# A change to a kernel

A Trainium2 kernel in raw Bass. Each change is traced through the code before it is run; then its result is given, and at the end why.

## The inputs

The reference program's inputs, by name, type and shape:

~~~text
L0_attn_hidden_states: float32 [8, 512, 128]
L0_attn_Wq: float32 [128, 128]
L0_attn_bq: float32 [128]
L0_attn_Wk: float32 [128, 128]
L0_attn_bk: float32 [128]
L0_attn_Wv: float32 [128, 128]
L0_attn_bv: float32 [128]
L0_attn_Wo: float32 [128, 128]
L0_attn_bo: float32 [128]
L0_attn_lambda_q1: float32 [16]
L0_attn_lambda_k1: float32 [16]
L0_attn_lambda_q2: float32 [16]
L0_attn_lambda_k2: float32 [16]
L0_attn_ln_w: float32 [128]
L0_attn_ln_b: float32 [128]
L0_ffn_W1: float32 [8, 128, 512]
L0_ffn_b1: float32 [8, 512]
L0_ffn_W2: float32 [8, 512, 128]
L0_ffn_b2: float32 [8, 128]
~~~

## The kernel

This version passes the check below. Parts that the changes do not touch are left out, as marked.

~~~python
import concourse.bass as bass
from concourse import mybir
from contextlib import ExitStack
F32 = mybir.dt.float32
BF16 = mybir.dt.bfloat16
I32 = mybir.dt.int32
ALU = mybir.AluOpType
ACT = mybir.ActivationFunctionType
AX = mybir.AxisListType
P = 128
B, S, D = 8, 512, 128
HEADS, HD = 8, 16
HALF = HEADS // 2
C = S // P
NT = B * C
EXP = 8
FF = 4 * D
FC = FF // P
FT = NT + (EXP * (P - 1)) // P
LAM_INIT = 0.8
OUT_SCALE = 1.0 - LAM_INIT
EPS = 1e-5
SCALE = 1.0 / HD ** 0.5
PARTS = 3
Q_PART = [0, 1, 2, 0, 1, 0]
K_PART = [0, 0, 0, 1, 1, 2]
MAX_ROW = len(Q_PART) * HD
KROWS = MAX_ROW + PARTS
VW = 32
STK = 3
PR = 8
T_W1, T_B1, T_B2 = 0, FF, FF + FC
TW = FF + FC + D
PW = 2 * TW - D
LAG = 24
LN_GROUPS = ((0, 1), (1, 3), (3, 6), (6, 8))
POOL_NORM = (6, 7)
STATS_AT = (-60, -59, -58, -57, -56, -55, -54, -52)
SHIFT_AT = (-58.5, -56.5, -51.5, -50)
NORM_AT = (-58, -56.4, -55.2, -48, -47.9, -47.8, -49, -48.9)
FOLD_QK_AT = -57.95
QKV_AT = (-57.9, 4, 40, 72, 104, 136, 168, 186)
PEELED = (0,)
PROJECT_AT = ((-55.9, -55.6),)
PEEL_AT = (((-55.5, -55.3), (-55.4, -55.25)),)
STACK_AT = (((-55.58, -55.45, -55.28), (-55.57, -55.35, -55.2)),)
B2_AT = -48.5
ROUTE_AT = (-47, -46, -40.5)
TOKENS_AT = -45
ROWS_AT = (-44, -43.9, -43.8, -43.7)
INVERT_AT = -40
W2_AT = -47.2
B1_AT = -46.5
W1_LAST_AT = -47.6
SMALL_AT = -47.4
ONES_AT = -47.1
FFN_FIRST = 6.0
FFN_PACE = 6.0
H1, D0, D1 = 1.01, 3.3, 3.85
TT = 1.5
EXP_OFF, PV_OFF = 0.2, 3.5
Z_SLACK = 4
FOLD_AT = 9
TANH, GATE = 0.7, 1.7
GATE_SCALE = 0.25
LOAD_Y_AT = 242.6
FINISH_AT = (256.5, 258.5, 260.5, 262.5, 264.5, 266.5, 271.5)
PREPARE_AT = 273
HALVES = 2
ROW_GROUPS = 4
RING = 3
DRAIN = NT * HEADS - LAG
ACT_TILES = 4
WB = 3
XS = 3
YB = 2
def schedule():
    steps = []
    def at(time, *step):
        steps.append((time, len(steps), step))
    for b in range(B):
# ... lines 82 to 117 left out
    for g in range(len(LN_GROUPS)):
        at(SHIFT_AT[g], "shift", g)
    at(FOLD_QK_AT, "fold_qk")
    at(W2_AT, "load_w2")
    at(ONES_AT, "ones")
    at(W1_LAST_AT, "load_w1_last")
    at(SMALL_AT, "load_small")
    for i in range(2):
        at(B2_AT + 0.01 * i, "b2", i)
    at(FOLD_AT, "fold")
    at(FOLD_AT + 5.1, "bias_o")
    at(B1_AT, "b1")
    for i in range(3):
        at(ROUTE_AT[i], "route", i)
    at(TOKENS_AT, "tokens")
    for q in range(ROW_GROUPS):
        at(ROWS_AT[q], "rows", q)
    at(INVERT_AT, "invert")
    t = FFN_FIRST
    for f in range(FT):
        at(t - 6, "load_tile", f)
        at(t - TT, "turn_tile", f)
# ... lines 140 to 153 left out
def gated_attention_moe(nc, x, wq, bq, wk, bk, wv, bv, wo, bo, lq1, lk1, lq2, lk2,
                        ln_w, ln_b, w1, b1, w2, b2, out):
    steps = schedule()
    uses, fills = {}, {}
    for s in steps:
        if s == ("route", 1) or s[0] in ("invert", "transpose_x", "project", "values", "turn_max", "turn_o", "turn_z",
                                         "project_o", "bias_o", "b1", "b2", "peel", "turn_tile", "down_first", "hidden"):
            uses[s] = len(set(uses.values()))
        elif s[0] == "down":
            uses[s] = uses[("down_first", s[1])]
# ... lines 164 to 167 left out
    xn_rows = nc.dram_tensor("xn_rows", (NT * P + 1, D), F32, kind="Internal").ap()
    y_rows = nc.dram_tensor("y_rows", (NT * P + 1 + FT, D), F32, kind="Internal").ap()
    ctx = ExitStack()
    with ctx:
        def sb(name, shape, dt=F32):
            return ctx.enter_context(nc.sbuf_tensor(name, shape, dt))
        def bank(name):
            return ctx.enter_context(nc.psum_tensor(name, [P, 512], F32))
        def sem(name):
            return ctx.enter_context(nc.semaphore(name))
        ident = sb("ident", [P, P])
        before = sb("before", [P, P])
        ones = sb("ones", [P, P])
        iota_bf = sb("iota_bf", [P, P], BF16)
        row_of = sb("row_of", [P, 1])
        iota = sb("iota", [P, 40])
# ... lines 184 to 204 left out
        table = sb("table", [P, (EXP + 1) * TW])
# ... lines 206 to 214 left out
        parts = sb("parts", [P, 2, PARTS, S], BF16)
        rest = sb("rest", [P, 2, S])
        qs = sb("qs", [P, STK, HEADS, S], BF16)
# ... lines 218 to 224 left out
        minus_bf = sb("minus_bf", [P, P], BF16)
        ones_bf = sb("ones_bf", [PARTS, S], BF16)
        b1_rows = sb("b1_rows", [EXP * FC, P])
        probs = sb("probs", [P, PR, S])
        b2_rows = probs[0:2, 0:2, :].rearrange("p a n -> p (a n)")
        oT = sb("oT", [P, 2, S])
        inv_sum = sb("inv_sum", [P, C * HALF])
        attn = sb("attn", [P, 2, C, D])
# ... lines 233 to 248 left out
        tile_base = sb("tile_base", [P, EXP])
# ... lines 250 to 252 left out
        texp_f = sb("texp_f", [P, FT])
        texp = sb("texp", [P, FT], I32)
# ... lines 255 to 258 left out
        pair = sb("pair", [P, WB, PW])
# ... lines 260 to 264 left out
        cmp = work[:, 0:512]
# ... lines 266 to 278 left out
        slot_tile = work[:, 2000:2000 + NT // 2].bitcast(BF16)
        iota_i = work[:, 1280:1280 + P].bitcast(I32)
        row_of_i = work[:, 1408:1409].bitcast(I32)
        flat_pair = pair[:, :, :].rearrange("p a w -> p (a w)")
        at_row = flat_pair[:, 0:NT * P // 2].bitcast(BF16).rearrange("p (t r) -> p t r", r=P)
        token = (flat_pair[:, NT * P // 2:NT * P // 2 + NT * FT].bitcast(BF16)
                 .rearrange("p (t k f) -> p t k f", k=2, f=FT))
        y_sb = sb("y_sb", [P, YB, D])
        tanh = sb("tanh", [P, D])
        score_bank = [bank("score0"), bank("score1")]
        exp_bank = [bank("exp0"), bank("exp1")]
# ... lines 290 to 298 left out
        w2_loaded = sem("w2_loaded")
        shift_ready = sem("shift_ready")
        b1_loaded = sem("b1_loaded")
        b2_loaded = sem("b2_loaded")
# ... lines 303 to 310 left out
        table_ready = sem("table_ready")
# ... lines 312 to 316 left out
        shared_filled = sem("shared_filled")
# ... lines 318 to 323 left out
        stacked = [sem(f"stacked{i}") for i in range(STK)]
# ... lines 325 to 328 left out
        max_split = sem("max_split")
        max_turned = sem("max_turned")
        max_stacked = sem("max_stacked")
        b1_ready = sem("b1_ready")
        ones_stacked = sem("ones_stacked")
        exp_filled = sem("exp_filled")
        exp_done = sem("exp_done")
# ... lines 336 to 345 left out
        at_row_ready = sem("at_row_ready")
        token_ready = sem("token_ready")
        slots_split = sem("slots_split")
        inverse_ready = sem("inverse_ready")
# ... lines 350 to 352 left out
        texp_ready = sem("texp_ready")
# ... lines 354 to 357 left out
        y_ready = sem("y_ready")
# ... lines 359 to 367 left out
        block = ctx.enter_context(nc.Block())
        def row(ap):
            return ap.rearrange("(a n) -> a n", a=1)
        SMALL = 6
        def tokens_of(s):
            b, half = s[1:]
            pieces = HALVES if b == B - 1 else 1
            return C // pieces * half, C // pieces
        @block.sync
        def _(sp):
            def load_x(b):
                sp.dma_start(xin[:, C * b:C * b + C, :], x_v[b]).then_inc(x_loaded[b], 16)
            for b in range(B):
# ... lines 381 to 383 left out
                pick = slice(EXP // 2 * half, EXP // 2 * (half + 1))
                sp.dma_start(tab[:, pick, T_W1:T_W1 + FF],
                             w1[pick].rearrange("e d n -> d e n")).then_inc(expert_loaded, 16)
            for i, e in ((0, 0), (1, 1)):
                sp.dma_start(b2_rows[i:i + 1, 0:(EXP - e) * D], b2[e:EXP].rearrange("(a e) d -> a (e d)", a=1)).then_inc(b2_loaded, 16)
            sp.dma_start(b2_rows[1:2, (EXP - 1) * D:EXP * D], b2[0:1]).then_inc(b2_loaded, 16)
            sp.dma_start(b1_rows[:, :], b1.rearrange("e (c p) -> (e c) p", p=P)).then_inc(b1_loaded, 16)
            sp.wait_ge(dve_consts, 1)
            sp.dma_start(xn_rows[0:1, :], zeros[0:1, 0:D]).then_inc(xn_stored, 16)
            def stack(queue, b, j):
                i, half = divmod(j, 2)
                dst, order = ((qs, Q_PART), (ks, K_PART))[i]
                for blk in range(3 * half, 3 * half + 3):
                    queue.dma_start(dst[blk:MAX_ROW:len(Q_PART), b % STK, :, :],
                                    parts[:, i, order[blk], :]).then_inc(stacked[b % STK], 16)
            for s in steps:
                kind = s[0]
                if kind == "stack":
                    b, j = s[1:]
                    sp.wait_ge(low_ready, 2 * b + j // 2 + 1)
                    if b >= STK:
                        sp.wait_ge(exp_done, 32 * (b - STK + 1))
                    stack(sp, b, j)
                elif kind == "stack_part":
                    b, i, k = s[1:]
                    sp.wait_ge((high_ready, mid_ready, low_ready)[k], 2 * b + i + 1)
                    dst, order = ((qs, Q_PART), (ks, K_PART))[i]
                    for blk in range(len(order)):
                        if order[blk] == k:
                            sp.dma_start(dst[blk:MAX_ROW:len(Q_PART), b % STK, :, :],
                                         parts[:, i, k, :]).then_inc(stacked[b % STK], 16)
                elif kind == "load_w1_last":
                    sp.dma_start(tab[:, EXP, T_W1:T_W1 + FF], w1[0]).then_inc(expert_loaded, 16)
                elif kind == "load_small":
                    sp.dma_start(lams[:, 0, :], row(lq1).to_broadcast([P, HD])).then_inc(lam_dots, 16)
                    sp.dma_start(lams[:, 1, :], row(lq2).to_broadcast([P, HD])).then_inc(lam_dots, 16)
                    sp.dma_start(lams[:, 2, :], row(lk1).to_broadcast([P, HD])).then_inc(lam_dots, 16)
                    sp.dma_start(lams[:, 3, :], row(lk2).to_broadcast([P, HD])).then_inc(lam_dots, 16)
                    sp.dma_start(wv_sb[:, :], wv).then_inc(small_loaded, 16)
                    sp.dma_start(bv_sb[:, :], row(bv).to_broadcast([P, D])).then_inc(small_loaded, 16)
                    sp.dma_start(wo_sb[:, :], wo).then_inc(small_loaded, 16)
                    sp.dma_start(bo_sb[:, :], row(bo).to_broadcast([P, D])).then_inc(small_loaded, 16)
# ... lines 426 to 443 left out
                elif kind == "load_tile":
                    f = s[1]
                    if f == 0:
                        sp.wait_ge(texp_ready, 1)
                        sp.wait_ge(inverse_ready, 1)
                        sp.wait_ge(expert_loaded, 16 * 3)
                        sp.wait_ge(table_ready, 2)
                        sp.wait_ge(b1_ready, 1)
                    if f >= WB:
                        sp.wait_ge(y_ready, f - WB + 1)
                    e = sp.value_load(texp[0:1, f:f + 1], min_val=0, max_val=EXP - 1)
                    sp.dma_start(pair[:, f % WB, :], table[:, bass.ds(e * TW, PW)]).then_inc(pair_loaded[f % WB], 16)
                elif kind == "load_y":
                    for i in range(YB):
                        sp.wait_ge(y_stored[i], 16 * len(range(i, FT, YB)))
                    for b in range(B):
                        sp.dma_start(yg[:, C * b:C * b + C, :], by_token[1][:, C * b:C * b + C, :]).then_inc(y_loaded[b], 16)
# ... lines 461 to 476 left out
        def _(pool):
            chain = [0]
            def link(ins):
                chain[0] += 1
                ins.then_inc(pool_chain, 1)
                pool.wait_ge(pool_chain, chain[0])
# ... lines 483 to 497 left out
            for s in steps:
# ... lines 499 to 513 left out
                elif kind == "load_tile":
# ... lines 515 to 518 left out
                    if f >= XS:
                        pool.wait_ge(xsT_ready, f - XS + 1)
                    pool.indirect_dma_start(
                        xs[:, f % XS, :], None, xn_rows,
                        bass.IndirectOffsetOnAxis(ap=inverse[:, f:f + 1], axis=0)).then_inc(tile_loaded[f % XS], 16)
                elif kind == "split":
                    b, i = s[1:]
                    n = 2 * b + i
                    pool.wait_ge(rest_ready, n + 1 - 2 * len(PEELED))
                    pool.wait_ge(stacked[(b - 1) % STK], 12 * 16 * ((b - 1) // STK + 1))
                    g.tensor_copy(parts[:, i, 1, :], rest[:, i, :]).then_inc(mid_ready, 1)
                    pool.wait_ge(mid_ready, n + 1)
                    g.tensor_tensor(parts[:, i, 2, :], rest[:, i, :], parts[:, i, 1, :],
                                    ALU.subtract).then_inc(low_ready, 1)
                elif kind == "norm_o":
                    b = s[1]
                    pool.wait_ge(stats_o_ready, b + 1)
                    if b >= 1:
                        pool.wait_ge(z_ready, b)
                    link(g.tensor_scalar(var_eps_o[:, :], mv_o[:, :, 1], EPS, None, ALU.add))
                    g.tensor_tensor(rstd_o[:, :], var_eps_o[:, :], neg_half[:, 0:C], ALU.pow).then_inc(rstd_o_ready, 1)
                elif kind == "store_tile":
                    f = s[1]
                    if f == 0:
                        pool.wait_ge(y_row_ready, 1)
                    pool.wait_ge(gate_ready, f + 1)
                    pool.indirect_dma_start(
                        y_rows, bass.IndirectOffsetOnAxis(ap=y_row[:, f:f + 1], axis=0),
                        y_sb[:, f % YB, :], None).then_inc(y_stored[f % YB], 16)
        @block.scalar
        def _(act):
            a = nc.scalar
            act.dma_start(wq_sb[:, :], wq).then_inc(qk_loaded, 16)
            act.dma_start(wk_sb[:, :], wk).then_inc(qk_loaded, 16)
            for i, vec in enumerate((bq, bk)):
                act.dma_start(qk_bias[:, i:i + 1], vec.rearrange("(h d) -> d h", d=HD),
                              allow_slow_non_contiguous=True).then_inc(qk_bias_loaded, 16)
            w2_tab = w2_sb[:, :].rearrange("p (e c n) -> p e c n", c=FC, n=D)
            for s in steps:
                kind = s[0]
                shared = ring[uses[s] % RING] if s in uses else None
                if kind == "fold_qk":
                    act.wait_ge(qk_loaded, 16 * 2)
                    for i, w in enumerate((wq_sb, wk_sb)):
                        last = a.activation(wqk[:, i, :].rearrange("p (d h) -> p h d", d=HD),
                                            w[:, :].rearrange("p (h d) -> p h d", d=HD), ACT.Copy)
                    last.then_inc(qk_folded, 1)
                elif kind == "load_w2":
                    for e in range(EXP):
                        act.dma_start(w2_tab[:, e, :, :],
                                      w2[e].rearrange("(c p) n -> p c n", p=P)).then_inc(w2_loaded, 16)
                    act.dma_start(w2_tab[:, EXP, :, :],
                                  w2[0].rearrange("(c p) n -> p c n", p=P)).then_inc(w2_loaded, 16)
                elif kind == "b2":
                    i = s[1]
                    act.wait_ge(shared_filled, fills[s])
                    tab = table[:, :].rearrange("p (e w) -> p e w", e=EXP + 1)
                    a.activation(tab[:, FC * i:FC * (i + 1), T_B2:T_B2 + D],
                                 shared[:, :].rearrange("p (e d) -> p e d", d=D), ACT.Copy).then_inc(table_ready, 1)
                elif kind == "transpose_x" and s[1] in PEELED:
                    act.wait_ge(shared_filled, fills[s])
                    a.activation(xT[:, s[1], :], shared[:, :], ACT.Copy).then_inc(xT_ready, 1)
                elif kind == "norm" and s[1] not in POOL_NORM:
                    b = s[1]
                    act.wait_ge(shift_ready, 1 + [b >= end for _, end in LN_GROUPS].index(False))
                    for t in range(C * b, C * b + C):
                        last = a.activation(xn[:, t, :], xin[:, t, :], ACT.Identity,
                                            bias=shift[:, t:t + 1], scale=rstd[:, t:t + 1])
                    last.then_inc(xn_ready[b], 1)
                elif kind == "fold":
                    act.wait_ge(lam_dots, 65)
                    a.activation(lam_exp[:, :], lam_dot[:, :], ACT.Exp).then_inc(lam_exps, 1)
                elif kind == "project":
                    b, i = s[1:]
                    act.wait_ge(shared_filled, fills[s])
                    if b == 0:
                        act.wait_ge(qk_bias_loaded, 16 * 2)
                    if b >= 1:
                        act.wait_ge(stacked[(b - 1) % STK], 12 * 16 * ((b - 1) // STK + 1))
                    a.activation(parts[:, i, 0, :], shared[:, :], ACT.Identity,
                                 bias=qk_bias[:, i:i + 1]).then_inc(high_ready, 1)
                elif kind == "peel":
                    b, i, k = s[1:]
                    act.wait_ge(shared_filled, fills[s])
                    a.activation(parts[:, i, k, :], shared[:, :], ACT.Identity,
                                 bias=qk_bias[:, i:i + 1]).then_inc((mid_ready, low_ready)[k - 1], 1)
                elif kind == "exp":
                    n = s[1]
                    act.wait_ge(exp_filled, n + 1)
                    if n >= PR:
                        act.wait_ge(pv_done, (n - PR) // 4 + 1)
                    a.activation(probs[:, n % PR, :], exp_banks[n][:, :], ACT.Exp,
                                 scale=SCALE).then_inc(exp_done, 1)
                elif kind == "copy_o":
                    grp = s[1]
                    act.wait_ge(pv_done, 4 * grp + 4)
                    if grp >= 2:
                        act.wait_ge(shared_filled, fills[("turn_o", grp - 2)])
                    a.activation(oT[:, grp % 2, :], pv_bank[:, :], ACT.Copy).then_inc(o_copied, 1)
                elif kind == "turn_z":
# ... lines 619 to 641 left out
        def _(dve):
            v = nc.vector
            chain = [0]
            def link(ins):
                chain[0] += 1
                ins.then_inc(dve_chain, 1)
                dve.wait_ge(dve_chain, chain[0])
# ... lines 649 to 668 left out
            def count_groups():
                dve.wait_ge(iota_ready, 1)
                two = cmp[:, 0:2 * NT].rearrange("p (t k) -> p t k", k=2)
                link(v.tensor_tensor(two, xin[:, :, 0:2], rstd[:, :].unsqueeze(2).to_broadcast([P, NT, 2]), ALU.mult))
                link(v.tensor_tensor(two, two, shift[:, :].unsqueeze(2).to_broadcast([P, NT, 2]), ALU.add))
                link(v.tensor_tensor(v01[:, :], two[:, :, 0], two[:, :, 1], ALU.add))
                link(v.scalar_tensor_tensor(v_abs[:, :], v01[:, :], -1.0, v01[:, :], ALU.mult, ALU.max))
                link(v.tensor_copy(whole_i, v_abs[:, :]))
                v.tensor_scalar(sign[:, :], v01[:, :], 0.0, 2.0, ALU.is_ge, ALU.mult)
                link(v.tensor_copy(n_abs[:, :], whole_i))
                link(v.tensor_tensor(over, n_abs[:, :], v_abs[:, :], ALU.is_gt))
                link(v.tensor_tensor(n_abs[:, :], n_abs[:, :], over, ALU.subtract))
                link(v.scalar_tensor_tensor(h[:, :], sign[:, :], -1.0, n_abs[:, :], ALU.add, ALU.mult))
                link(v.tensor_copy(whole_i, h[:, :]))
                link(v.tensor_scalar(whole_i, whole_i, EXP - 1, None, ALU.bitwise_and))
                link(v.tensor_copy(h[:, :], whole_i))
                link(v.tensor_tensor(onehot[:, :, :], h[:, :].unsqueeze(1).to_broadcast([P, EXP, NT]),
                                     iota[:, 0:EXP].unsqueeze(2).to_broadcast([P, EXP, NT]), ALU.is_equal))
                v.tensor_reduce(count[:, :], onehot[:, :, :], AX.X, ALU.add).then_inc(count_ready, 1)
                flat = work[:, 768:1024]
                link(v.tensor_tensor_scan(flat, work[:, 512:768], zeros,
                                          0.0, ALU.add, ALU.add))
                v.tensor_tensor(seen[:, :, :], seen[:, :, :], onehot[:, :, :], ALU.subtract).then_inc(seen_ready, 1)
            def make_slots(fill, shared):
                dve.wait_ge(shared_filled, fill)
                link(v.tensor_scalar(tile_base[:, :], shared[:, EXP:2 * EXP], P - 1.0, None, ALU.add))
                link(v.tensor_copy(full_i, tile_base[:, :]))
                link(v.tensor_scalar(full_i, full_i, 7, None, ALU.logical_shift_right))
                link(v.tensor_copy(tiles_of[:, :], full_i))
                link(v.tensor_tensor_scan(tile_end[:, :], tiles_of[:, :], zeros[:, 0:EXP], 0.0, ALU.add, ALU.add))
                link(v.tensor_tensor(tile_base[:, :], tile_end[:, :], tiles_of[:, :], ALU.subtract))
                v.scalar_tensor_tensor(base[:, :], tile_base[:, :], float(P), shared[:, 0:EXP],
                                       ALU.mult, ALU.add).then_inc(counts_read, 1)
                dve.wait_ge(counts_read, 1)
                dve.wait_ge(seen_ready, 1)
                link(v.tensor_tensor(base[:, :], base[:, :], seen[:, :, 0], ALU.subtract))
                link(v.tensor_tensor(seen[:, :, :], seen[:, :, :],
                                     base[:, :].unsqueeze(2).to_broadcast([P, EXP, NT]), ALU.add))
                link(v.tensor_tensor(seen[:, :, :], seen[:, :, :], onehot[:, :, :], ALU.mult))
                link(v.tensor_reduce(slot_f[:, :], seen[:, :, :].rearrange("p e t -> p t e"), AX.X, ALU.add))
                v.tensor_copy(slot[:, :], slot_f[:, :]).then_inc(slots_ready, 1)
                dve.wait_ge(slots_ready, 1)
                v.tensor_scalar(slot_row_i, slot[:, :], P - 1, None, ALU.bitwise_and)
                link(v.tensor_scalar(slot_tile_i, slot[:, :], 7, None, ALU.logical_shift_right))
                v.tensor_copy(slot_row, slot_row_i)
                v.tensor_copy(slot_tile, slot_tile_i).then_inc(slots_split, 1)
            def find_tokens():
                dve.wait_ge(slots_split, 1)
                link(v.tensor_tensor(in_tile, slot_tile.unsqueeze(2).to_broadcast([P, NT, FT]),
                                     iota_bf[:, 0:FT].unsqueeze(1).to_broadcast([P, NT, FT]), ALU.is_equal))
                v.tensor_tensor(token[:, :, 0, :], in_tile,
                                iota_bf[:, 1:NT + 1].unsqueeze(2).to_broadcast([P, NT, FT]), ALU.mult)
                v.tensor_scalar(token[:, :, 1, :], in_tile, row_of[:, 0:1], None, ALU.mult).then_inc(token_ready, 1)
            def find_rows(q):
                for t in range(NT // ROW_GROUPS * q, NT // ROW_GROUPS * (q + 1)):
                    last = v.tensor_scalar(at_row[:, t, :], iota_bf[:, :], slot_row[:, t:t + 1], None, ALU.is_equal)
                last.then_inc(at_row_ready, 1)
            def tile_experts():
                c1 = cmp[:, 0:FT * (EXP - 1)].rearrange("p (f e) -> p f e", e=EXP - 1)
                link(v.tensor_tensor(c1, iota[:, 0:FT].unsqueeze(2).to_broadcast([P, FT, EXP - 1]),
                                     tile_base[:, 1:EXP].unsqueeze(1).to_broadcast([P, FT, EXP - 1]), ALU.is_ge))
                link(v.tensor_reduce(texp_f[:, :], c1, AX.X, ALU.add))
                v.tensor_copy(texp[:, :], texp_f[:, :]).then_inc(texp_ready, 1)
            for s in steps:
                kind = s[0]
                shared = ring[uses[s] % RING] if s in uses else None
# ... lines 735 to 783 left out
                elif kind == "split_max":
# ... lines 785 to 793 left out
                    link(v.tensor_copy(part[1], max_rest[:, g2, :]))
                    v.tensor_tensor(part[2], max_rest[:, g2, :], part[1], ALU.subtract).then_inc(max_split, 1)
                elif kind == "turn_max":
                    grp = s[1]
                    dve.wait_ge(shared_filled, fills[s])
                    if grp >= 2:
                        dve.wait_ge(max_stacked, 16 * (grp - 1))
                    v.tensor_copy(max_rows[:, grp % 2, :], shared[0:PARTS * 16, 0:P // 2].bitcast(BF16)).then_inc(max_turned, 1)
                elif kind == "b1":
                    dve.wait_ge(shared_filled, fills[s])
                    tab = table[:, :].rearrange("p (e w) -> p e w", e=EXP + 1)
                    rows = shared[:, 0:EXP * FC].rearrange("p (e c) -> p e c", c=FC)
                    v.tensor_copy(tab[:, 0:EXP, T_B1:T_B1 + FC], rows)
                    v.tensor_copy(tab[:, EXP, T_B1:T_B1 + FC], rows[:, 0, :]).then_inc(b1_ready, 1)
                elif kind == "turn_o":
                    grp = s[1]
                    b, g2 = divmod(grp, 2)
                    dve.wait_ge(shared_filled, fills[s])
                    if grp >= 4:
                        dve.wait_ge(z_ready, b - 1)
# ... lines 814 to 870 left out
                elif kind == "invert":
                    dve.wait_ge(shared_filled, fills[s])
                    link(v.tensor_reduce(inverse_f[:, :], shared[:, 0:2 * FT].rearrange("p (k f) -> p f k", k=2),
                                         AX.X, ALU.add))
                    v.tensor_copy(inverse[:, :], inverse_f[:, :]).then_inc(inverse_ready, 1)
                    link(v.tensor_scalar(spare[:, :], inverse_f[:, :], 0.0, None, ALU.is_equal))
                    link(v.scalar_tensor_tensor(spare_f[:, :], iota[:, 0:FT], float(NT * P + 1), spare[:, :],
                                                ALU.add, ALU.mult))
                    v.tensor_tensor(y_row[:, :], inverse_f[:, :], spare_f[:, :], ALU.add).then_inc(y_row_ready, 1)
                elif kind == "route":
                    if s[1] == 0:
                        count_groups()
                    elif s[1] == 1:
                        make_slots(fills[s], shared)
                    else:
                        tile_experts()
                elif kind == "turn_tile":
                    f = s[1]
                    dve.wait_ge(shared_filled, fills[s])
                    if f >= 2:
                        dve.wait_ge(shared_filled, fills[("hidden", f - 2, 1)])
                    v.tensor_copy(xsT[:, f % 2, :], shared[:, 0:P]).then_inc(xsT_ready, 1)
                elif kind == "hidden" and s[2] == 1 and s[1] >= ACT_TILES:
# ... lines 894 to 931 left out
        def _(pe):
            t = nc.tensor
            def free(use):
                if use >= RING:
                    pe.wait_ge(*reader[use - RING])
            reader = {}
            for s, use in uses.items():
                kind = s[0]
                reader[use] = {
                    "transpose_x": lambda: (xT_ready, s[1] + 1),
                    "project": lambda: ((high_ready, 2 * s[1] + s[2] + 1) if s[1] in PEELED else
                                        (rest_ready, 2 * (s[1] - len(PEELED)) + s[2] + 1)),
                    "peel": lambda: ((mid_ready, low_ready)[s[3] - 1], 2 * s[1] + s[2] + 1),
                    "b2": lambda: (table_ready, s[1] + 1),
                    "values": lambda: (va_ready, s[1] + 1),
                    "turn_max": lambda: (max_turned, s[1] + 1),
                    "b1": lambda: (b1_ready, 1),
                    "turn_o": lambda: (attn_ready, s[1] + 1),
                    "turn_z": lambda: (zT_ready, s[1] + s[2] + 1),
                    "project_o": lambda: (s_ready, s[1] + s[2] + 1),
# ... lines 952 to 954 left out
                    "turn_tile": lambda: (xsT_ready, s[1] + 1),
# ... lines 956 to 961 left out
            for s in steps:
# ... lines 963 to 975 left out
                elif kind == "project":
# ... lines 977 to 981 left out
                    free(uses[s])
                    t.matmul(shared[:, :], wqk[:, i, :], xT[:, b % 2, :], start=True, stop=True).then_inc(shared_filled, 1)
                elif kind == "peel":
                    b, i, k = s[1:]
                    free(uses[s])
                    t.matmul(shared[:, :], wqk[:, i, :], xT[:, b % 2, :], start=True, stop=False)
                    for part in range(k):
                        pe.wait_ge((high_ready, mid_ready)[part], 2 * b + i + 1)
                        last = t.matmul(shared[:, :], minus_bf[:, :], parts[:, i, part, :],
                                        start=False, stop=(part == k - 1))
                    last.then_inc(shared_filled, 1)
                elif kind == "b2":
                    i = s[1]
                    pe.wait_ge(b2_loaded, 16 * 3)
                    free(uses[s])
                    t.matmul(shared[:, :], ones[0:2, :], b2_rows[:, FF * i:FF * (i + 1)],
                             start=True, stop=True).then_inc(shared_filled, 1)
                elif kind == "values":
                    b = s[1]
                    if b == 0:
# ... lines 1002 to 1008 left out
                elif kind == "score":
                    n = s[1]
                    b, col = divmod(n, HEADS * C)
                    hh, c = divmod(col, C)
                    if col == 0:
                        pe.wait_ge(stacked[b % STK], 12 * 16 * (b // STK + 1))
                    if n >= 2:
                        pe.wait_ge(max_taken, n - 1)
                    t.matmul(score_bank[n % 2][:, :], qs[0:MAX_ROW, b % STK, hh, c * P:(c + 1) * P],
                             ks[0:MAX_ROW, b % STK, hh, :], start=True, stop=True).then_inc(score_filled, 1)
                elif kind == "turn_max":
                    grp = s[1]
                    pe.wait_ge(max_split, grp + 1)
                    free(uses[s])
                    t.transpose(shared[0:PARTS * 16, 0:P // 2].bitcast(BF16),
                                max_parts[:, grp % 2, :, :].rearrange("p j n -> p (j n)"),
                                ident_bf[:, :]).then_inc(shared_filled, 1)
                elif kind == "b1":
                    pe.wait_ge(b1_loaded, 16)
                    free(uses[s])
                    t.transpose(shared[:, 0:EXP * FC], b1_rows[:, :], ident[0:EXP * FC, 0:EXP * FC]).then_inc(shared_filled, 1)
                elif kind == "exp":
                    n = s[1]
                    b, r = divmod(n, HEADS * C)
# ... lines 1033 to 1084 left out
                elif kind == "route" and s[1] == 1:
                    pe.wait_ge(count_ready, 1)
                    free(uses[s])
                    t.matmul(shared[:, 0:EXP], before[:, :], count[:, :], start=True, stop=True)
                    t.matmul(shared[:, EXP:2 * EXP], ones[:, :], count[:, :], start=True, stop=True).then_inc(shared_filled, 1)
                elif kind == "invert":
                    pe.wait_ge(token_ready, 1)
                    free(uses[s])
                    for q in range(ROW_GROUPS):
                        pe.wait_ge(at_row_ready, q + 1)
                        for tok in range(NT // ROW_GROUPS * q, NT // ROW_GROUPS * (q + 1)):
                            last = t.matmul(shared[:, 0:2 * FT], at_row[:, tok, :],
                                            token[:, tok, :, :].rearrange("p k f -> p (k f)"),
                                            start=(tok == 0), stop=(tok == NT - 1))
                    last.then_inc(shared_filled, 1)
                elif kind == "turn_tile":
# ... lines 1101 to 1131 left out
_INS = ["L0_attn_hidden_states", "L0_attn_Wq", "L0_attn_bq", "L0_attn_Wk", "L0_attn_bk", "L0_attn_Wv", "L0_attn_bv",
        "L0_attn_Wo", "L0_attn_bo", "L0_attn_lambda_q1", "L0_attn_lambda_k1", "L0_attn_lambda_q2",
        "L0_attn_lambda_k2", "L0_attn_ln_w", "L0_attn_ln_b", "L0_ffn_W1", "L0_ffn_b1", "L0_ffn_W2", "L0_ffn_b2"]
_OUTS = [((8, 512, 128), "float32")]
def kernel(**inputs):
# ... lines 1137 to 1142 left out
    for name in _INS:
        a = _np.ascontiguousarray(inputs[name])
        arrays[f"in_{name}_dram"] = a
        args.append(nc.dram_tensor(f"in_{name}_dram", a.shape, _mybir.dt.from_np(a.dtype), kind="ExternalInput").ap())
    for i, (shape, dtype) in enumerate(_OUTS):
        dt = _mybir.dt.from_np(_np.dtype(dtype))
        args.append(nc.dram_tensor(f"out_{i}_dram", shape, dt, kind="ExternalOutput").ap())
# ... lines 1150 to 1153 left out
~~~

## The check

Each version is built for the chip and then run in the instruction-level simulator with its race detector on. The run must end, and the outputs must be finite and agree with the reference within bounds. A version can fail by a data race, a semaphore race, a deadlock, NaN or inf, wrong values, a read of memory that it has not written, or a refusal by the build. The simulator fills memory that was never written with NaN and refuses most reads of bytes that still belong to an earlier tile.

## Change 1, to the kernel above

~~~diff
--- before.py
+++ after.py
@@ -34,40 +34,43 @@
 PW = 2 * TW - D
 LAG = 24
 LN_GROUPS = ((0, 1), (1, 3), (3, 6), (6, 8))
-POOL_NORM = (6, 7)
+POOL_NORM = (4, 5, 6, 7)
 STATS_AT = (-60, -59, -58, -57, -56, -55, -54, -52)
 SHIFT_AT = (-58.5, -56.5, -51.5, -50)
-NORM_AT = (-58, -56.4, -55.2, -48, -47.9, -47.8, -49, -48.9)
+NORM_AT = (-58, -56.4, -49.9, -47.93, -49.2, -49.1, -49, -48.95)
 FOLD_QK_AT = -57.95
-QKV_AT = (-57.9, 4, 40, 72, 104, 136, 168, 186)
-PEELED = (0,)
-PROJECT_AT = ((-55.9, -55.6),)
-PEEL_AT = (((-55.5, -55.3), (-55.4, -55.25)),)
-STACK_AT = (((-55.58, -55.45, -55.28), (-55.57, -55.35, -55.2)),)
-B2_AT = -48.5
-ROUTE_AT = (-47, -46, -40.5)
+QKV_AT = (-57.9, -50, 40, 72, 104, 136, 168, 186)
+PEELED = (0, 1)
+PROJECT_AT = ((-55.9, -55.6), (-47.95, -45.9))
+PEEL_AT = (((-55.5, -55.3), (-55.4, -55.25)), ((-45.5, -45.3), (-45.4, -45.2)))
+STACK_AT = (((-55.58, -55.45, -55.28), (-55.57, -55.35, -55.2)), ((12.1, 12.3, 12.5), (12.2, 12.4, 12.6)))
+BIAS_AT = -58.2
+BIAS_COPY_AT = -45.45
+ROUTE_AT = (-48.8, -48.7)
+EXPERTS_AT = (-40.5, -39.9)
+FIRST_TILES = 3
 TOKENS_AT = -45
 ROWS_AT = (-44, -43.9, -43.8, -43.7)
 INVERT_AT = -40
-W2_AT = -47.2
-B1_AT = -46.5
-W1_LAST_AT = -47.6
-SMALL_AT = -47.4
-ONES_AT = -47.1
+Y_ROW_AT = -39
+W2_AT = (-49.85, -49.8, -49.75, -47.92, -47.91, -47.9, -45.85, -45.8, -45.48)
+W1_LAST_AT = -50.2
+SMALL_AT = -50.1
+ONES_AT = -45
 FFN_FIRST = 6.0
 FFN_PACE = 6.0
 H1, D0, D1 = 1.01, 3.3, 3.85
 TT = 1.5
 EXP_OFF, PV_OFF = 0.2, 3.5
 Z_SLACK = 4
-FOLD_AT = 9
+FOLD_AT = 6.5
 TANH, GATE = 0.7, 1.7
 GATE_SCALE = 0.25
 LOAD_Y_AT = 242.6
 FINISH_AT = (256.5, 258.5, 260.5, 262.5, 264.5, 266.5, 271.5)
 PREPARE_AT = 273
 HALVES = 2
-ROW_GROUPS = 4
+ROW_ENDS = (10, 20, 28, 32)
 RING = 3
 DRAIN = NT * HEADS - LAG
 ACT_TILES = 4
@@ -118,21 +121,23 @@
     for g in range(len(LN_GROUPS)):
         at(SHIFT_AT[g], "shift", g)
     at(FOLD_QK_AT, "fold_qk")
-    at(W2_AT, "load_w2")
+    for expert in range(EXP + 1):
+        at(W2_AT[expert], "load_w2", expert)
     at(ONES_AT, "ones")
     at(W1_LAST_AT, "load_w1_last")
     at(SMALL_AT, "load_small")
-    for i in range(2):
-        at(B2_AT + 0.01 * i, "b2", i)
+    at(BIAS_AT, "bias_rows")
+    at(BIAS_COPY_AT, "bias_copy")
     at(FOLD_AT, "fold")
     at(FOLD_AT + 5.1, "bias_o")
-    at(B1_AT, "b1")
-    for i in range(3):
+    for i in range(2):
         at(ROUTE_AT[i], "route", i)
+        at(EXPERTS_AT[i], "experts", i)
     at(TOKENS_AT, "tokens")
-    for q in range(ROW_GROUPS):
+    for q in range(len(ROW_ENDS)):
         at(ROWS_AT[q], "rows", q)
     at(INVERT_AT, "invert")
+    at(Y_ROW_AT, "y_rows")
     t = FFN_FIRST
     for f in range(FT):
         at(t - 6, "load_tile", f)
@@ -157,7 +162,7 @@
     uses, fills = {}, {}
     for s in steps:
         if s == ("route", 1) or s[0] in ("invert", "transpose_x", "project", "values", "turn_max", "turn_o", "turn_z",
-                                         "project_o", "bias_o", "b1", "b2", "peel", "turn_tile", "down_first", "hidden"):
+                                         "project_o", "bias_o", "peel", "turn_tile", "down_first", "hidden"):
             uses[s] = len(set(uses.values()))
         elif s[0] == "down":
             uses[s] = uses[("down_first", s[1])]
@@ -226,6 +231,7 @@
         ones_bf = sb("ones_bf", [PARTS, S], BF16)
         b1_rows = sb("b1_rows", [EXP * FC, P])
         probs = sb("probs", [P, PR, S])
+        early_parts = probs[:, 2:2 + PARTS, :].bitcast(BF16).rearrange("p j (i n) -> p i j n", n=S)
         b2_rows = probs[0:2, 0:2, :].rearrange("p a n -> p (a n)")
         oT = sb("oT", [P, 2, S])
         inv_sum = sb("inv_sum", [P, C * HALF])
@@ -279,9 +285,8 @@
         slot_tile = work[:, 2000:2000 + NT // 2].bitcast(BF16)
         iota_i = work[:, 1280:1280 + P].bitcast(I32)
         row_of_i = work[:, 1408:1409].bitcast(I32)
-        flat_pair = pair[:, :, :].rearrange("p a w -> p (a w)")
-        at_row = flat_pair[:, 0:NT * P // 2].bitcast(BF16).rearrange("p (t r) -> p t r", r=P)
-        token = (flat_pair[:, NT * P // 2:NT * P // 2 + NT * FT].bitcast(BF16)
+        at_row = qs[:, STK - 1, :, :].rearrange("p h n -> p (h n)").rearrange("p (t r) -> p t r", r=P)
+        token = (probs[:, 2 + PARTS:PR, :].rearrange("p a n -> p (a n)")[:, 0:NT * FT].bitcast(BF16)
                  .rearrange("p (t k f) -> p t k f", k=2, f=FT))
         y_sb = sb("y_sb", [P, YB, D])
         tanh = sb("tanh", [P, D])
@@ -329,7 +334,7 @@
         max_split = sem("max_split")
         max_turned = sem("max_turned")
         max_stacked = sem("max_stacked")
-        b1_ready = sem("b1_ready")
+        bias_filled = sem("bias_filled")
         ones_stacked = sem("ones_stacked")
         exp_filled = sem("exp_filled")
         exp_done = sem("exp_done")
@@ -369,6 +374,8 @@
         def row(ap):
             return ap.rearrange("(a n) -> a n", a=1)
         SMALL = 6
+        def parts_of(b):
+            return early_parts if b == 1 else parts
         def tokens_of(s):
             b, half = s[1:]
             pieces = HALVES if b == B - 1 else 1
@@ -384,10 +391,6 @@
                 pick = slice(EXP // 2 * half, EXP // 2 * (half + 1))
                 sp.dma_start(tab[:, pick, T_W1:T_W1 + FF],
                              w1[pick].rearrange("e d n -> d e n")).then_inc(expert_loaded, 16)
-            for i, e in ((0, 0), (1, 1)):
-                sp.dma_start(b2_rows[i:i + 1, 0:(EXP - e) * D], b2[e:EXP].rearrange("(a e) d -> a (e d)", a=1)).then_inc(b2_loaded, 16)
-            sp.dma_start(b2_rows[1:2, (EXP - 1) * D:EXP * D], b2[0:1]).then_inc(b2_loaded, 16)
-            sp.dma_start(b1_rows[:, :], b1.rearrange("e (c p) -> (e c) p", p=P)).then_inc(b1_loaded, 16)
             sp.wait_ge(dve_consts, 1)
             sp.dma_start(xn_rows[0:1, :], zeros[0:1, 0:D]).then_inc(xn_stored, 16)
             def stack(queue, b, j):
@@ -407,11 +410,13 @@
                 elif kind == "stack_part":
                     b, i, k = s[1:]
                     sp.wait_ge((high_ready, mid_ready, low_ready)[k], 2 * b + i + 1)
+                    if b == 1:
+                        sp.wait_ge(y_ready, 1)
                     dst, order = ((qs, Q_PART), (ks, K_PART))[i]
                     for blk in range(len(order)):
                         if order[blk] == k:
                             sp.dma_start(dst[blk:MAX_ROW:len(Q_PART), b % STK, :, :],
-                                         parts[:, i, k, :]).then_inc(stacked[b % STK], 16)
+                                         parts_of(b)[:, i, k, :]).then_inc(stacked[b % STK], 16)
                 elif kind == "load_w1_last":
                     sp.dma_start(tab[:, EXP, T_W1:T_W1 + FF], w1[0]).then_inc(expert_loaded, 16)
                 elif kind == "load_small":
@@ -445,10 +450,10 @@
                     f = s[1]
                     if f == 0:
                         sp.wait_ge(texp_ready, 1)
-                        sp.wait_ge(inverse_ready, 1)
                         sp.wait_ge(expert_loaded, 16 * 3)
-                        sp.wait_ge(table_ready, 2)
-                        sp.wait_ge(b1_ready, 1)
+                        sp.wait_ge(table_ready, 1)
+                    if f == FIRST_TILES:
+                        sp.wait_ge(texp_ready, 2)
                     if f >= WB:
                         sp.wait_ge(y_ready, f - WB + 1)
                     e = sp.value_load(texp[0:1, f:f + 1], min_val=0, max_val=EXP - 1)
@@ -525,7 +530,8 @@
                     b, i = s[1:]
                     n = 2 * b + i
                     pool.wait_ge(rest_ready, n + 1 - 2 * len(PEELED))
-                    pool.wait_ge(stacked[(b - 1) % STK], 12 * 16 * ((b - 1) // STK + 1))
+                    writer = b - 1 if b > 2 else 0
+                    pool.wait_ge(stacked[writer % STK], 12 * 16 * (writer // STK + 1))
                     g.tensor_copy(parts[:, i, 1, :], rest[:, i, :]).then_inc(mid_ready, 1)
                     pool.wait_ge(mid_ready, n + 1)
                     g.tensor_tensor(parts[:, i, 2, :], rest[:, i, :], parts[:, i, 1, :],
@@ -550,6 +556,11 @@
             a = nc.scalar
             act.dma_start(wq_sb[:, :], wq).then_inc(qk_loaded, 16)
             act.dma_start(wk_sb[:, :], wk).then_inc(qk_loaded, 16)
+            for i, e in ((0, 0), (1, 1)):
+                act.dma_start(b2_rows[i:i + 1, 0:(EXP - e) * D],
+                              b2[e:EXP].rearrange("(a e) d -> a (e d)", a=1)).then_inc(b2_loaded, 16)
+            act.dma_start(b2_rows[1:2, (EXP - 1) * D:EXP * D], b2[0:1]).then_inc(b2_loaded, 16)
+            act.dma_start(b1_rows[:, :], b1.rearrange("e (c p) -> (e c) p", p=P)).then_inc(b1_loaded, 16)
             for i, vec in enumerate((bq, bk)):
                 act.dma_start(qk_bias[:, i:i + 1], vec.rearrange("(h d) -> d h", d=HD),
                               allow_slow_non_contiguous=True).then_inc(qk_bias_loaded, 16)
@@ -564,17 +575,18 @@
                                             w[:, :].rearrange("p (h d) -> p h d", d=HD), ACT.Copy)
                     last.then_inc(qk_folded, 1)
                 elif kind == "load_w2":
-                    for e in range(EXP):
-                        act.dma_start(w2_tab[:, e, :, :],
-                                      w2[e].rearrange("(c p) n -> p c n", p=P)).then_inc(w2_loaded, 16)
-                    act.dma_start(w2_tab[:, EXP, :, :],
-                                  w2[0].rearrange("(c p) n -> p c n", p=P)).then_inc(w2_loaded, 16)
-                elif kind == "b2":
-                    i = s[1]
-                    act.wait_ge(shared_filled, fills[s])
+                    e = s[1]
+                    act.dma_start(w2_tab[:, e, :, :],
+                                  w2[e % EXP].rearrange("(c p) n -> p c n", p=P)).then_inc(w2_loaded, 16)
+                elif kind == "bias_copy":
+                    act.wait_ge(bias_filled, 1)
                     tab = table[:, :].rearrange("p (e w) -> p e w", e=EXP + 1)
-                    a.activation(tab[:, FC * i:FC * (i + 1), T_B2:T_B2 + D],
-                                 shared[:, :].rearrange("p (e d) -> p e d", d=D), ACT.Copy).then_inc(table_ready, 1)
+                    for i in range(2):
+                        a.activation(tab[:, FC * i:FC * (i + 1), T_B2:T_B2 + D],
+                                     score_bank[i][:, :].rearrange("p (e d) -> p e d", d=D), ACT.Copy)
+                    rows = exp_bank[0][:, 0:EXP * FC].rearrange("p (e c) -> p e c", c=FC)
+                    a.activation(tab[:, 0:EXP, T_B1:T_B1 + FC], rows, ACT.Copy)
+                    a.activation(tab[:, EXP, T_B1:T_B1 + FC], rows[:, 0, :], ACT.Copy).then_inc(table_ready, 1)
                 elif kind == "transpose_x" and s[1] in PEELED:
                     act.wait_ge(shared_filled, fills[s])
                     a.activation(xT[:, s[1], :], shared[:, :], ACT.Copy).then_inc(xT_ready, 1)
@@ -593,18 +605,21 @@
                     act.wait_ge(shared_filled, fills[s])
                     if b == 0:
                         act.wait_ge(qk_bias_loaded, 16 * 2)
-                    if b >= 1:
-                        act.wait_ge(stacked[(b - 1) % STK], 12 * 16 * ((b - 1) // STK + 1))
-                    a.activation(parts[:, i, 0, :], shared[:, :], ACT.Identity,
+                    if b >= 2:
+                        writer = b - 1 if b > 2 else 0
+                        act.wait_ge(stacked[writer % STK], 12 * 16 * (writer // STK + 1))
+                    a.activation(parts_of(b)[:, i, 0, :], shared[:, :], ACT.Identity,
                                  bias=qk_bias[:, i:i + 1]).then_inc(high_ready, 1)
                 elif kind == "peel":
                     b, i, k = s[1:]
                     act.wait_ge(shared_filled, fills[s])
-                    a.activation(parts[:, i, k, :], shared[:, :], ACT.Identity,
+                    a.activation(parts_of(b)[:, i, k, :], shared[:, :], ACT.Identity,
                                  bias=qk_bias[:, i:i + 1]).then_inc((mid_ready, low_ready)[k - 1], 1)
                 elif kind == "exp":
                     n = s[1]
                     act.wait_ge(exp_filled, n + 1)
+                    if n == 2:
+                        act.wait_ge(stacked[1], 12 * 16)
                     if n >= PR:
                         act.wait_ge(pv_done, (n - PR) // 4 + 1)
                     a.activation(probs[:, n % PR, :], exp_banks[n][:, :], ACT.Exp,
@@ -720,15 +735,16 @@
                                 iota_bf[:, 1:NT + 1].unsqueeze(2).to_broadcast([P, NT, FT]), ALU.mult)
                 v.tensor_scalar(token[:, :, 1, :], in_tile, row_of[:, 0:1], None, ALU.mult).then_inc(token_ready, 1)
             def find_rows(q):
-                for t in range(NT // ROW_GROUPS * q, NT // ROW_GROUPS * (q + 1)):
+                for t in range(ROW_ENDS[q - 1] if q else 0, ROW_ENDS[q]):
                     last = v.tensor_scalar(at_row[:, t, :], iota_bf[:, :], slot_row[:, t:t + 1], None, ALU.is_equal)
                 last.then_inc(at_row_ready, 1)
-            def tile_experts():
-                c1 = cmp[:, 0:FT * (EXP - 1)].rearrange("p (f e) -> p f e", e=EXP - 1)
-                link(v.tensor_tensor(c1, iota[:, 0:FT].unsqueeze(2).to_broadcast([P, FT, EXP - 1]),
-                                     tile_base[:, 1:EXP].unsqueeze(1).to_broadcast([P, FT, EXP - 1]), ALU.is_ge))
-                link(v.tensor_reduce(texp_f[:, :], c1, AX.X, ALU.add))
-                v.tensor_copy(texp[:, :], texp_f[:, :]).then_inc(texp_ready, 1)
+            def tile_experts(first, end):
+                n = end - first
+                c1 = cmp[:, 3 * FT:3 * FT + n * (EXP - 1)].rearrange("p (f e) -> p f e", e=EXP - 1)
+                link(v.tensor_tensor(c1, iota[:, first:end].unsqueeze(2).to_broadcast([P, n, EXP - 1]),
+                                     tile_base[:, 1:EXP].unsqueeze(1).to_broadcast([P, n, EXP - 1]), ALU.is_ge))
+                link(v.tensor_reduce(texp_f[:, first:end], c1, AX.X, ALU.add))
+                v.tensor_copy(texp[:, first:end], texp_f[:, first:end]).then_inc(texp_ready, 1)
             for s in steps:
                 kind = s[0]
                 shared = ring[uses[s] % RING] if s in uses else None
@@ -799,12 +815,6 @@
                     if grp >= 2:
                         dve.wait_ge(max_stacked, 16 * (grp - 1))
                     v.tensor_copy(max_rows[:, grp % 2, :], shared[0:PARTS * 16, 0:P // 2].bitcast(BF16)).then_inc(max_turned, 1)
-                elif kind == "b1":
-                    dve.wait_ge(shared_filled, fills[s])
-                    tab = table[:, :].rearrange("p (e w) -> p e w", e=EXP + 1)
-                    rows = shared[:, 0:EXP * FC].rearrange("p (e c) -> p e c", c=FC)
-                    v.tensor_copy(tab[:, 0:EXP, T_B1:T_B1 + FC], rows)
-                    v.tensor_copy(tab[:, EXP, T_B1:T_B1 + FC], rows[:, 0, :]).then_inc(b1_ready, 1)
                 elif kind == "turn_o":
                     grp = s[1]
                     b, g2 = divmod(grp, 2)
@@ -873,6 +883,8 @@
                     link(v.tensor_reduce(inverse_f[:, :], shared[:, 0:2 * FT].rearrange("p (k f) -> p f k", k=2),
                                          AX.X, ALU.add))
                     v.tensor_copy(inverse[:, :], inverse_f[:, :]).then_inc(inverse_ready, 1)
+                elif kind == "y_rows":
+                    dve.wait_ge(inverse_ready, 1)
                     link(v.tensor_scalar(spare[:, :], inverse_f[:, :], 0.0, None, ALU.is_equal))
                     link(v.scalar_tensor_tensor(spare_f[:, :], iota[:, 0:FT], float(NT * P + 1), spare[:, :],
                                                 ALU.add, ALU.mult))
@@ -882,8 +894,8 @@
                         count_groups()
                     elif s[1] == 1:
                         make_slots(fills[s], shared)
-                    else:
-                        tile_experts()
+                elif kind == "experts":
+                    tile_experts(FIRST_TILES if s[1] else 0, FT if s[1] else FIRST_TILES)
                 elif kind == "turn_tile":
                     f = s[1]
                     dve.wait_ge(shared_filled, fills[s])
@@ -942,10 +954,8 @@
                     "project": lambda: ((high_ready, 2 * s[1] + s[2] + 1) if s[1] in PEELED else
                                         (rest_ready, 2 * (s[1] - len(PEELED)) + s[2] + 1)),
                     "peel": lambda: ((mid_ready, low_ready)[s[3] - 1], 2 * s[1] + s[2] + 1),
-                    "b2": lambda: (table_ready, s[1] + 1),
                     "values": lambda: (va_ready, s[1] + 1),
                     "turn_max": lambda: (max_turned, s[1] + 1),
-                    "b1": lambda: (b1_ready, 1),
                     "turn_o": lambda: (attn_ready, s[1] + 1),
                     "turn_z": lambda: (zT_ready, s[1] + s[2] + 1),
                     "project_o": lambda: (s_ready, s[1] + s[2] + 1),
@@ -987,15 +997,17 @@
                     t.matmul(shared[:, :], wqk[:, i, :], xT[:, b % 2, :], start=True, stop=False)
                     for part in range(k):
                         pe.wait_ge((high_ready, mid_ready)[part], 2 * b + i + 1)
-                        last = t.matmul(shared[:, :], minus_bf[:, :], parts[:, i, part, :],
+                        last = t.matmul(shared[:, :], minus_bf[:, :], parts_of(b)[:, i, part, :],
                                         start=False, stop=(part == k - 1))
                     last.then_inc(shared_filled, 1)
-                elif kind == "b2":
-                    i = s[1]
+                elif kind == "bias_rows":
                     pe.wait_ge(b2_loaded, 16 * 3)
-                    free(uses[s])
-                    t.matmul(shared[:, :], ones[0:2, :], b2_rows[:, FF * i:FF * (i + 1)],
-                             start=True, stop=True).then_inc(shared_filled, 1)
+                    for i in range(2):
+                        t.matmul(score_bank[i][:, :], ones[0:2, :], b2_rows[:, FF * i:FF * (i + 1)],
+                                 start=True, stop=True)
+                    pe.wait_ge(b1_loaded, 16)
+                    t.transpose(exp_bank[0][:, 0:EXP * FC], b1_rows[:, :],
+                                ident[0:EXP * FC, 0:EXP * FC]).then_inc(bias_filled, 1)
                 elif kind == "values":
                     b = s[1]
                     if b == 0:
@@ -1012,6 +1024,8 @@
                     hh, c = divmod(col, C)
                     if col == 0:
                         pe.wait_ge(stacked[b % STK], 12 * 16 * (b // STK + 1))
+                    if n == 0:
+                        pe.wait_ge(table_ready, 1)
                     if n >= 2:
                         pe.wait_ge(max_taken, n - 1)
                     t.matmul(score_bank[n % 2][:, :], qs[0:MAX_ROW, b % STK, hh, c * P:(c + 1) * P],
@@ -1023,10 +1037,6 @@
                     t.transpose(shared[0:PARTS * 16, 0:P // 2].bitcast(BF16),
                                 max_parts[:, grp % 2, :, :].rearrange("p j n -> p (j n)"),
                                 ident_bf[:, :]).then_inc(shared_filled, 1)
-                elif kind == "b1":
-                    pe.wait_ge(b1_loaded, 16)
-                    free(uses[s])
-                    t.transpose(shared[:, 0:EXP * FC], b1_rows[:, :], ident[0:EXP * FC, 0:EXP * FC]).then_inc(shared_filled, 1)
                 elif kind == "exp":
                     n = s[1]
                     b, r = divmod(n, HEADS * C)
@@ -1090,9 +1100,9 @@
                 elif kind == "invert":
                     pe.wait_ge(token_ready, 1)
                     free(uses[s])
-                    for q in range(ROW_GROUPS):
+                    for q in range(len(ROW_ENDS)):
                         pe.wait_ge(at_row_ready, q + 1)
-                        for tok in range(NT // ROW_GROUPS * q, NT // ROW_GROUPS * (q + 1)):
+                        for tok in range(ROW_ENDS[q - 1] if q else 0, ROW_ENDS[q]):
                             last = t.matmul(shared[:, 0:2 * FT], at_row[:, tok, :],
                                             token[:, tok, :, :].rearrange("p k f -> p (k f)"),
                                             start=(tok == 0), stop=(tok == NT - 1))
~~~

### Trace

1. Hunks in order.
- Constants: four pool norms, PEELED=(0,1), new times, ROW_ENDS, FIRST_TILES=3.
- schedule(): per-expert load_w2; bias_rows, bias_copy, experts and y_rows steps; b1, b2 and the third route step dropped.
- `uses`: b1 and b2 leave the ring.
- Views: `early_parts` on probs slots 2..4; `at_row` moves to qs slot 2; `token` to probs slots 5..7.
- `bias_filled` replaces `b1_ready`; `parts_of` is added.
- SP: bias loads removed; `stack_part` for b=1 waits `y_ready`; load_tile waits change.
- Pool split: `writer`.
- ACT: bias loads, load_w2, bias_copy, project, peel, exp waits.
- DVE: find_rows, tile_experts, y_rows, b1 removed.
- PE: readers, peel, bias_rows, score wait, invert loop.
Parts of fold, kernel and schedule are left out.

2. View sizes. FT = 32 + (8*127)//128 = 39. `early_parts`: [P,3,512] fp32 becomes [P,3,1024] bf16, split as i=2, n=512. `token`: 32*39 = 1248 floats of 1536, viewed as 2496 = 32*2*39 bf16. `at_row`: HEADS*S = 4096 = 32*128 bf16, exactly one qs slot. b2_rows holds probs slots 0 and 1. All are disjoint and in bounds.

3. Do exps overwrite live data in probs? exp n writes slot n%8. Slots 0 and 1 held b2_rows, read by bias_rows on PE. `score` n=0 waits `table_ready` 1, which follows bias_copy and `bias_filled`, so slots 0 and 1 are free. Slots 2..4: `if n == 2: act.wait_ge(stacked[1], 12 * 16)` covers the DMA reads of early_parts; the peel matmuls reading them finished before low_ready, hence before the DMAs of part 2, which the 192 includes. ACT is FIFO, so n=3 and n=4 inherit the wait. Slots 5..7 hold token, read by invert at -40. exp n=5 needs `exp_filled` 6 from a PE step later than invert, and the Trainium skill's TensorE page says MATMULs start and complete in program order. Ordered.

4. Does the batch 2 stack overwrite at_row? `stack` b=2 waits low_ready 5. That comes from Pool split(2,0), after rest_ready 1, whose producer reads the bank filled by project(2,0), at about 40 on PE, after invert. The chain is complete. qs rows from MAX_ROW up are max rows for batch 2 by their role, and are later still; the lines that stack max and ones rows are left out.

5. Batch 1 counts. Q_PART has 3, 2, 1 blocks of parts 0, 1, 2 and K_PART the same: 12 DMAs, 192 on stacked[1], matching the score wait and the exp n=2 wait. high_ready reaches 3 and 4 on project(1,i). mid_ready and low_ready reach 3, 4 in order: peels at -45.5 (i=0) and -45.4 (i=1) for k=1, -45.3 and -45.2 for k=2. Pool's n=4 then makes 5. Could Pool's fifth increment come before ACT's fourth? PE's ring waits on the peel readers (low_ready 3, 4) before it reaches project(2), and rest_ready follows that, so no.

6. Writer of parts. b=2: `writer` = 0, stacked[0] at 192, as parts was last read by batch 0's stack. b=3: writer 2, stacked[2] at 192. b=7: writer 6, stacked[0] at 12*16*3, batches 0, 3 and 6. Both the ACT project and the Pool split use the same rule. The DVE code that reads parts for project is left out; its rest_ready count printed as `2 * (b - len(PEELED))` agrees with two peeled batches.

7. Can `sp.wait_ge(y_ready, 1)` close a cycle? At 12.1 SP has already issued load_tile 0 (time 0), 1 (6) and, if tile times keep the pace, 2 (12). y_ready 1 needs tile 0's hidden and down work, placed near 6 to 10. Would PE already sit in score n=32, waiting stacked[1]? The score times are left out, but QKV_AT[2]=40 must precede score n=64 on PE, in the passing code too; a score time of n-24 would put batch 2's first score at 40 with its projection not yet made. That argues for score n at about n and exp about 24 later, so n=32 falls well after tile 0. ACT's exp n=2 is then also after tile 0's tanh. Not shown line by line, but no cycle appears.

8. bias_rows. Matmuls: lhsT ones[0:2,:], rhs [2,512] fp32 into one full bank each; transpose of [32,128] gives [128,32] in exp_bank[0]. `start=True` on both, separate banks. ACT reads after `bias_filled`, carried by the last PE instruction, and program-order completion covers the earlier two. The next PE write of score_bank is gated by `table_ready`, and exp_bank comes later on the same queue. No bank is shared by two engines at once.

9. Who fills ones and ident before -58.2? The step waits only b2_loaded and b1_loaded, and stands before transpose_x(0). The passing b2 and b1 steps also lacked a local wait for the constants, so an earlier wait on PE exists; whether it stands before the loop (left out) or inside transpose_x (left out) cannot be read. This stays an open risk with no printed fault.

10. Bias loads on ACT: two rows of b2_rows, row 1 in 0:896 and 896:1024, disjoint; b2_loaded 48, b1_loaded 16. Same bytes, same counts. SBUF is fresh there.

11. load_w2: nine DMAs on nine steps, `w2[e % EXP]` gives w2[0] for e=8; total 144 as before. W1 and bias columns in table do not overlap. `table_ready` now counts one, and SP waits one.

12. tile_experts. First call: n=3, c1 at columns 117..137. Second: n=36, 117..368, inside cmp's 512, leaving 0..116 (three FT rows) alone. iota[:, 3:39] fits 40 columns. tile_base persists from make_slots. texp 0..2 then 3..38: SP reads f=0..2 after texp_ready 1 and f=3 after 2, so the second write never meets an unordered SP read. Another engine reading texp f>=3 would be ordered by pair_loaded if it waits for the tile first; that code is left out.

13. Dropped `inverse_ready` on SP: pair no longer holds at_row or token, so loading pair needs nothing from invert. Pool's gather reads `inverse`; its f==0 lines are left out and unchanged. y_rows reads inverse_f at -39, after the linked reduce, and store_tile waits y_row_ready. c1 of experts 1 stays clear of the first 117 columns.

14. find_rows and invert both walk 0..10, 10..20, 20..28, 28..32; at_row_ready reaches 4; start at tok 0, stop at 31. Consistent.

15. Remaining places. transpose_x(1) goes to ACT, slot 1 of xT, before project(1,0) at -47.95. route 1 (-48.7) follows DVE's shift at -50 and count_groups. Fold at 6.5 still waits lam_dots 65. ACT norms skip 4..7; Pool's norm body is left out, and shift groups precede those times. Placement of values(1) is left out.

16. Weighing. No printed line gives a fault. The riskiest new access is exp n=2..4 over early_parts, closed by `act.wait_ge(stacked[1], 12 * 16)`; bias_rows' early read of ones and ident is the main unseen point, a data race if it is not covered. The forecast is a pass.

Verdict before the run: it passes the check (chance of passing: 80 in 100).

### Result

The version passed the check.

## Why change 1 passed

A near version failed with a data race:

~~~text
RaceCondition: Single-core race (core 0)
WRITE(pair) without proper synchronization with prior op READ(pair) which is PE instruction #38, but this WRITE is only synchronized with PE instructions through #29. The current op is SDMA packets on HWDGE queue of SP (qSPDynamicHW) engines 0,1,2,3,4,5,6,7,8,9,10,11,12,13,14,15 (#45 on engine 0).
Prior Instruction I-4699 :  PE Matmult wait:S[at_row_ready]>=1 out=[dt.float32@ring0_set:[[512, 128], [1, 78]]] in=[dt.bfloat16@pair_set+4096:[[6960, 128], [1, 78]], dt.bfloat16@pair_set:[[6960, 128], [1, 128]]] start_tensor_calc=True stop_tensor_calc=False tile_size=(128, 128) tile_position=(0, 0) 
[cut]
~~~

From that version to this one:

~~~diff
--- before.py
+++ after.py
@@ -286,7 +286,6 @@
         iota_i = work[:, 1280:1280 + P].bitcast(I32)
         row_of_i = work[:, 1408:1409].bitcast(I32)
-        flat_pair = pair[:, :, :].rearrange("p a w -> p (a w)")
-        at_row = flat_pair[:, 0:NT * P // 2].bitcast(BF16).rearrange("p (t r) -> p t r", r=P)
-        token = (flat_pair[:, NT * P // 2:NT * P // 2 + NT * FT].bitcast(BF16)
+        at_row = qs[:, STK - 1, :, :].rearrange("p h n -> p (h n)").rearrange("p (t r) -> p t r", r=P)
+        token = (probs[:, 2 + PARTS:PR, :].rearrange("p a n -> p (a n)")[:, 0:NT * FT].bitcast(BF16)
                  .rearrange("p (t k f) -> p t k f", k=2, f=FT))
         y_sb = sb("y_sb", [P, YB, D])
~~~

The place where the near version broke is SP's load into `pair`. The change removes `sp.wait_ge(inverse_ready, 1)` from `load_tile`. That wait ordered SP's DMA into `pair` behind the invert matmuls, because `inverse_ready` follows DVE's read of their result.

Of the waits left at f=0, `texp_ready` and `table_ready` follow PE's route and bias work, and `expert_loaded` counts the W1 loads; none of them follows invert.

The near version still kept `at_row` and `token` in `pair`. Its message names exactly that pair: the SP DMA's `WRITE(pair)` against a PE matmul that waits `at_row_ready`>=1 and reads `pair_set` (`at_row`) and `pair_set+4096` (`token`: 2048 floats are 4096 bf16). The write is ordered with PE through #29; the read is #38. Tile 0 fills floats 0 to 1159, over `at_row`.

Here `at_row = qs[:, STK - 1, ...]` and `token = (probs[:, 2 + PARTS:PR, ...]` take those reads out of `pair`. The new homes have later writers. The batch 2 stack waits `low_ready` 5, which depends on project(2,0); exp n=5 waits `exp_filled` 6. Both PE steps should stand after invert, though the printed schedule is partial.

The rule, from the message and the code: a DMA write needs a wait that follows another engine's last read of those bytes.

On a chip. No chip run of this version is shown, and a pass in the simulator leaves that open.

The trace in hindsight. The forecast was right. Step 13 decided it: "pair no longer holds at_row or token, so loading pair needs nothing from invert". That is the near version's fault, closed by the two views that the repair moves. Steps 3 and 4 then close the new homes. Step 16 ranks the exp writes over `early_parts` first, a different access; without its wait that is not run.

Steps 4 (role of the rows above `MAX_ROW`), 7 (score times) and 9 (filling of `ones` and `ident`) rested on left-out lines or guesses. The pass settles the cycle of step 7 and the open race of step 9 for the simulator only.

To carry over. When a change drops a wait before a DMA into a buffer that also served as scratch, list the scratch views still placed there and check that every engine's reads of them are ordered before that DMA. If the views move, check the first later writer of each new place.
